# A change to a kernel

A Trainium2 kernel in raw Bass. Each change is traced through the code before it is run; then its result is given, and at the end why.

## The inputs

From the reference program:

~~~python
kernel_name = 'mk_adj_ffn_d1_adj_256_5d840a'
~~~

The reference program's inputs, by name, type and shape:

~~~text
x: float32 [4096, 256]
adj: int32 [4096, 4096]
L0_gnn_W: float32 [4, 256, 64]
L0_gnn_a: float32 [4, 128, 1]
L0_ffn_ln1_w: float32 [256]
L0_ffn_ln2_w: float32 [256]
L0_ffn_wq: float32 [256, 256]
L0_ffn_wk: float32 [128, 256]
L0_ffn_wv: float32 [128, 256]
L0_ffn_wo: float32 [256, 256]
L0_ffn_router_w: float32 [8, 256]
L0_ffn_w1: float32 [8, 682, 256]
L0_ffn_w2: float32 [8, 256, 682]
L0_ffn_w3: float32 [8, 682, 256]
~~~

## The kernel

This version passes the check below. Parts that the changes do not touch are left out, as marked.

~~~python
from contextlib import ExitStack
import numpy as np
import concourse.bass as bass
from concourse import mybir
P = 128
N = 4096
C = 256
KC = C // P
NT = N // P
CH = 512
NC = N // CH
TPC = CH // P
H = 4
D = C // H
DA = D + 1
PARTS = 3
GW = PARTS * DA
KV = 2
# ... lines 19 to 22 left out
MF = HID // P
MR = HID - MF * P
# ... lines 25 to 27 left out
TOK = 256
# ... lines 29 to 52 left out
    def sb(self, name, shape, dt=F32):
        return self.ctx.enter_context(self.nc.sbuf_tensor(name, shape, dt))
    def bank(self, name, dt=F32, banks=1):
        cols = banks * (512 if dt == F32 else 1024)
        return self.ctx.enter_context(self.nc.psum_tensor(name, [P, cols], dt))
    def sem(self, name):
        if not self.sems:
            self.ctx.callback(self.clear)
        self.sems.append(self.nc.alloc_semaphore(name=name))
        return self.sems[-1]
# ... lines 63 to 67 left out
        self.eng, self.sem, self.n = eng, sem, 0
# ... lines 69 to 72 left out
def spread(ap, axis, count):
    ap = ap.unsqueeze(axis)
    shape = list(ap.shape)
    shape[axis] = count
    return ap.to_broadcast(shape)
# ... lines 78 to 83 left out
    last = chain.eng.tensor_tensor(y, y, t, ALU.mult)
# ... lines 85 to 88 left out
def graph_prepare(nc, io, keep):
# ... lines 90 to 92 left out
    BW = TPC * H * DA
    GROUPS = ((0, 1), (1, 3), (3, 5), (5, 7), (7, 8))
    GROUP_AFTER = {0: 1, 2: 2, 4: 3, 6: 4}
    with ExitStack() as ctx:
# ... lines 97 to 99 left out
        val = space[:].rearrange("p (b n d) -> p b n d", b=3, d=DA)
# ... lines 101 to 107 left out
        ident = m.sb("gp_ident", [P, P])
# ... lines 109 to 117 left out
        wh = m.sb("gp_wh", [P, NT, H, DA])
# ... lines 119 to 159 left out
        def _(sp):
# ... lines 161 to 167 left out
            sp.dma_start(ident[:], io["ident"]).then_inc(loaded, 16)
# ... lines 169 to 177 left out
        def _(pool):
            pool.memset(wh[:, :, :, D:DA], 1.0).then_inc(set_up, 1)
# ... lines 180 to 186 left out
        def _(pe):
# ... lines 188 to 195 left out
            def turn(unit):
# ... lines 197 to 199 left out
                for it in range(TPC):
                    for k in range(KC):
                        last = pe.transpose(ps_t[k][:, it * P:(it + 1) * P], xn[:, it, k * P:(k + 1) * P], ident[:])
# ... lines 203 to 221 left out
            pe.transpose(ps_r[:, 0:P], s1c.rearrange("p h t -> p (h t)"), ident[:]).then_inc(s1_turned, 1)
# ... lines 223 to 228 left out
        def _(act):
# ... lines 230 to 233 left out
            def keep_turned(unit):
# ... lines 235 to 237 left out
                for k in range(KC):
                    act.activation(xt[unit % 2][:, k, :], ps_t[k][:], ACT.Copy).then_inc(xt_kept, 1)
            def keep_rows(unit):
                for pair in range(2):
# ... lines 242 to 244 left out
                    act.activation(wh[:, of, :, 0:D], got[:, :, 0:C].rearrange("p b (h d) -> p b h d", h=H), ACT.Copy).then_inc(wh_kept, 1)
                    act.activation(keep.s[:, of, :, :], got[:, :, C:C + 2 * H].rearrange("p b (s h) -> p b s h", s=2), ACT.Copy).then_inc(s_kept, 1)
# ... lines 247 to 258 left out
            def part(i):
                n, e = i // 2, i % 2
                return (keep.ge, keep.gf)[e][:, n * TPC * H:(n + 1) * TPC * H, :]
            for i in range(BLOCKS + 1):
                if i < BLOCKS:
                    act.wait_ge(val_done, i + 1)
                    act.activation(part(i)[:, :, 0:DA], val[:, i % 3], ACT.Copy).then_inc(hi_done, 1)
                if i == 0:
# ... lines 267 to 270 left out
                    act.activation(rows, ps_r[:, 0:P], ACT.Copy).then_inc(rows_kept, 1)
                else:
                    act.wait_ge(rest_done, i)
                    act.activation(part(i - 1)[:, :, DA:2 * DA], val[:, (i - 1) % 3], ACT.Copy).then_inc(mid_done, 1)
        @block.vector
        def _(dve):
# ... lines 277 to 311 left out
            dve.tensor_tensor(d2, s2, spread(ca[:], 1, NT), ALU.subtract).then_inc(exps_in, 1)
            chain.step(dve.tensor_tensor(u, s1, spread(ca[:], 1, NT), ALU.add))
# ... lines 314 to 316 left out
            def part(i):
# ... lines 318 to 320 left out
            for i in range(BLOCKS + 2):
                if i < BLOCKS:
# ... lines 323 to 328 left out
                    dve.tensor_tensor(val[:, i % 3], wh[:, tiles, :, :].rearrange("p t h d -> p (t h) d"),
                                      spread((e2, f2)[e][:, tiles, :].rearrange("p t h -> p (t h)"), 2, DA), ALU.mult).then_inc(val_done, 1)
                if 1 <= i <= BLOCKS:
                    dve.wait_ge(hi_done, i)
                    dve.tensor_tensor(val[:, (i - 1) % 3], val[:, (i - 1) % 3], part(i - 1)[:, :, 0:DA], ALU.subtract).then_inc(rest_done, 1)
                if i >= 2:
                    dve.wait_ge(mid_done, i - 1)
                    dve.tensor_tensor(part(i - 2)[:, :, 2 * DA:3 * DA], val[:, (i - 2) % 3], part(i - 2)[:, :, DA:2 * DA], ALU.subtract).then_inc(lo_done, 1)
# ... lines 337 to 350 left out
def graph_attention(nc, io, keep):
# ... lines 352 to 366 left out
    with ExitStack() as ctx:
# ... lines 368 to 374 left out
        te = m.sb("ga_te", [P, TPC, 2, DA])
        lone = m.sb("ga_lone", [P, TPC, 1])
        den = m.sb("ga_den", [P, TPC, 1])
        acc = [m.bank(f"ga_acc{b}", F32, TPC) for b in range(2)]
# ... lines 379 to 392 left out
        def _(pool):
# ... lines 394 to 400 left out
        def _(sp):
# ... lines 402 to 419 left out
        def _(pe):
            with pe.Fori(0, NC) as c:
                for h in range(H):
                    pe.wait_ge(acc_free, c * H + (h + 1))
                    for n in range(QH):
                        for r, (mask, ready, used, g) in enumerate(((pos, pos_done, pos_used, keep.ge), (neg, neg_done, neg_used, keep.gf))):
                            pe.wait_ge(ready, c * (H * QH) + (h * QH + n + 1))
                            for j in range(QUAD):
                                jt = QUAD * n + j
                                for it in range(TPC):
                                    last = pe.matmul(acc[h % 2][:, it * 512 + r * GW:it * 512 + (r + 1) * GW],
                                                     mask[:, n % MASKS, j, it * P:(it + 1) * P], g[:, jt * H + h, :],
                                                     start=jt == 0 and r == 0, stop=jt == NT - 1, skip_group_check=True)
                            last.then_inc(used, 1)
        @block.scalar
        def _(act):
# ... lines 436 to 453 left out
        def _(dve):
            def tail(g, k):
                c, h = g // H, g % H
                parts = acc[h % 2][:].rearrange("p (i c) -> p i c", i=TPC)
# ... lines 458 to 466 left out
                elif k == 2:
                    dve.wait_ge(steps, before + 1)
                    dve.wait_ge(acc_free, g + 3)
                    ins = dve.tensor_tensor(te[:], te[:], spread(keep.ef[:, c * TPC:(c + 1) * TPC, h, :], 3, DA), ALU.mult)
                elif k < 7:
# ... lines 472 to 474 left out
                    elif k == 4:
                        ins = dve.tensor_scalar(lone[:], te[:, :, 0, D:DA], 0.0, None, ALU.is_equal)
                    elif k == 5:
                        ins = dve.tensor_tensor(den[:], te[:, :, 0, D:DA], lone[:], ALU.add)
# ... lines 479 to 518 left out
            def tails_at(g, n, half):
                if g > 0:
                    for k in TAIL_AT.get((n, half), ()):
                        tail(g - 1, k)
# ... lines 523 to 533 left out
            for k in range(7 + 2 * TPC):
                tail(HEADS - 1, k)
def products(pe, out, lhs, rhs, start=True, stop=True, shared=False):
    n = len(lhs)
    for k in range(n):
        (lh, ll), (rh, rl) = lhs[k], rhs[k]
        pe.matmul(out, lh, rh, start=start and k == 0, stop=False, skip_group_check=shared)
        pe.matmul(out, lh, rl, start=False, stop=False, skip_group_check=shared)
        last = pe.matmul(out, ll, rh, start=False, stop=stop and k == n - 1, skip_group_check=shared)
    return last
def project_qkv(nc, io, keep):
    with ExitStack() as ctx:
        m = Pool(nc, ctx)
        y = keep.y
        va, ident = keep.va, keep.ident
# ... lines 549 to 582 left out
        y_done = m.sem("pq_y_done")
# ... lines 584 to 612 left out
        def moved_before(c):
            return 16 * sum(moves(k) for k in range(c % 2, c, 2))
        @block.sync
        def _(sp):
            def load_trig(c, b):
                sp.dma_start(trig[b][:], io["trig"][:, :, bass.ds(c * CH, CH)]).then_inc(trig_in[b], 16)
            def chunk(c, b, last):
# ... lines 620 to 624 left out
                high, low = rh[b], rl[b]
                for j in range(3):
                    sp.wait_ge(rh_done, c * 3 + (j + 1))
                    sp.wait_ge(rl_done, c * 3 + (j + 1))
                    if j == 0 and c < EARLY:
                        for w in range(2):
# ... lines 631 to 633 left out
                            sp.dma_start(keep.qb[n][0:D, :].bitcast(F32), low[head, 0, :].bitcast(F32)).then_inc(moved[b], 16)
                    elif j < 2:
                        sp.dma_start(io["q_high"][j * P:(j + 1) * P, at], high[:, j, :].bitcast(F32)).then_inc(moved[b], 16)
                        sp.dma_start(io["q_low"][j * P:(j + 1) * P, at], low[:, j, :].bitcast(F32)).then_inc(moved[b], 16)
                    else:
                        sp.dma_start(keep.ks0[0:D, at].bitcast(F32), high[0:D, 2, :].bitcast(F32)).then_inc(moved[b], 16)
                        sp.dma_start(keep.ks0[D:P, at].bitcast(F32), low[0:D, 2, :].bitcast(F32)).then_inc(moved[b], 16)
                        sp.dma_start(keep.kb0[0:D, at].bitcast(F32), high[0:D, 2, :].bitcast(F32)).then_inc(moved[b], 16)
                        sp.dma_start(io["k_high"][D:P, at], high[D:P, 2, :].bitcast(F32)).then_inc(moved[b], 16)
                        sp.dma_start(io["k_low"][D:P, at], low[D:P, 2, :].bitcast(F32)).then_inc(moved[b], 16)
            for q in range(len(PIECES_X)):
                of = slice(*PIECES_X[q])
                sp.dma_start(y[:, of, :], io["out"][0:N, :].rearrange("(t p) f -> p t f", p=P)[:, of, :]).then_inc(x1_in[q], 16)
                if q == 0:
                    sp.dma_start(raw, io["w_qkv"].rearrange("(k p) o -> p k o", p=P)).then_inc(loaded, 16)
                    sp.dma_start(ln1[:], io["ln1"]).then_inc(loaded, 16)
                    sp.dma_start(ident[:], io["ident"]).then_inc(loaded, 16)
# ... lines 651 to 655 left out
        def _(pool):
            pool.memset(va[:, :, :, D:DA].bitcast(F32), 1.0).then_inc(ones_set, 1)
            pool.memset(va[:, :, :, DA + D:VW].bitcast(F32), 0.0).then_inc(ones_set, 1)
            pool.wait_ge(ones_set, 2)
            pool.memset(keep.kb0[D:DA, :].bitcast(F32), 1.0).then_inc(ones_set, 1)
            for tile, name in ((keep.identb, "ident"), (keep.late_k, "late_k"), (keep.late_q, "late_q")):
# ... lines 662 to 665 left out
        def _(act):
            def high_part(c, b):
                act.wait_ge(turned, c + 1)
                for k in range(KC):
                    act.activation(hh[b][:, k, :], ps_t[k][:], ACT.Copy, scale=ln1[:, k:k + 1]).then_inc(hh_done, 1)
            def normalise(c):
                for it in range(TPC):
                    t = bass.ds(c * TPC + it, 1)
                    act.activation(y[:, t, :], y[:, t, :], ACT.Identity, scale=rstd[:, t], bias=shift[:, t]).then_inc(y_done, 1)
                for it in range(TPC):
                    t = bass.ds(c * TPC + it, 1)
                    act.wait_ge(y_done, c * TPC + (it + 1))
                    act.activation(hn[:, it:it + 1, :], y[:, t, :], ACT.Copy, scale=rstd2[:, t]).then_inc(hn_done, 1)
# ... lines 679 to 685 left out
            def chunk(c, b, last):
# ... lines 687 to 690 left out
                for j in range(3):
# ... lines 692 to 695 left out
                    act.activation(rh[b][:, j, :], ta[:, j, :], ACT.Copy).then_inc(rh_done, 1)
                act.wait_ge(v_done, c + 1)
                act.activation(va[:, bass.ds(c * TPC, TPC), :, 0:D].rearrange("p t g d -> p (t g) d"),
                               ps_v[:].rearrange("p (t g d) -> p (t g) d", g=KV, d=D), ACT.Copy).then_inc(vh_done, 1)
            act.wait_ge(loaded, 16 * LOADS)
            act.activation(wh[:], raw, ACT.Copy).then_inc(wh_done, 1)
# ... lines 702 to 707 left out
        def _(pe):
            def turn(c):
                pe.wait_ge(hn_done, c * TPC + TPC)
                for k in range(KC):
                    for it in range(TPC):
                        last = pe.transpose(ps_t[k][:, it * P:(it + 1) * P], hn[:, it, k * P:(k + 1) * P], ident[:])
# ... lines 714 to 740 left out
        def _(dve):
# ... lines 742 to 747 left out
            def chunk(c, b, last):
# ... lines 749 to 757 left out
                    dve.wait_ge(tb_done, c * 3 + (j + 1))
                    dve.wait_ge(ta_done, c * 3 + (j + 1))
                    dve.tensor_tensor(ta[:, j, :], ta[:, j, :], tb[:, j, :], ALU.add).then_inc(rope_done, 1)
                    dve.wait_ge(rope_done, c * 3 + (j + 1))
                    dve.wait_ge(rh_done, c * 3 + (j + 1))
                    dve.tensor_tensor(rl[b][:, j, :], ta[:, j, :], rh[b][:, j, :].bitcast(F32), ALU.subtract).then_inc(rl_done, 1)
                dve.wait_ge(vh_done, c + 1)
                vt = va[:, bass.ds(c * TPC, TPC), :, :].rearrange("p t g d -> p (t g) d")
                dve.tensor_tensor(vt[:, :, DA:DA + D], ps_v[:].rearrange("p (t g d) -> p (t g) d", g=KV, d=D),
                                  vt[:, :, 0:D].bitcast(F32), ALU.subtract).then_inc(vl_done, 1)
            def stats(t):
                for q in range(len(PIECES_X)):
                    if t == PIECES_X[q][0]:
                        dve.wait_ge(x1_in[q], 16)
                dve.bn_stats(st[:, t, :], y[:, t, :]).then_inc(stats_done, 1)
            def scales(g):
                of = slice(*GROUPS[g])
                dve.wait_ge(stats_done, of.stop)
                layer_norm_tail(chain, st[:, of, :], mu[:, of], var[:, of], tmp[:, of], var_done, mean_square[:, of])
                inverse_root(chain, var[:, of], root[:, of], rstd[:, of], tmp[:, of], root_done, g + 1)
                chain.step(dve.scalar_tensor_tensor(shift[:, of], mu[:, of], -1.0, rstd[:, of], ALU.mult, ALU.mult))
                chain.step(dve.tensor_tensor(mean_square[:, of], mean_square[:, of], rstd[:, of], ALU.mult))
                chain.step(dve.tensor_tensor(mean_square[:, of], mean_square[:, of], rstd[:, of], ALU.mult))
                dve.tensor_scalar(mean_square[:, of], mean_square[:, of], 1e-6, None, ALU.add).then_inc(ms_done, 1)
                inverse_root(chain, mean_square[:, of], root[:, of], rstd2[:, of], tmp[:, of], root2_done, g + 1, scales_done)
            for t in range(GROUPS[0][1]):
                stats(t)
            scales(0)
            dve.wait_ge(loaded, 16 * LOADS)
            dve.wait_ge(wh_done, 1)
            dve.tensor_tensor(wl[:], raw, wh[:].bitcast(F32), ALU.subtract).then_inc(wl_done, 1)
            for t in range(GROUPS[0][1], NT // 2):
                stats(t)
            low_part(0, 0)
            for t in range(NT // 2, NT):
                stats(t)
            scales(1)
            run(dve, chunk)
def sequence_attention(nc, io, keep):
    QB = 6
    SCORES_AHEAD = 2
    SPREAD_AHEAD = 5
# ... lines 800 to 805 stand in the diff
    ROUNDS = [(0, c, b) for c in range(NC) for b in range(2)] + [(1, c, b) for c in reversed(range(NC)) for b in range(2)]
    R = len(ROUNDS)
    first = [(n, it, kc, CH if kc < c else (it + 1) * P) for n, (_, c, _) in enumerate(ROUNDS) for it in range(TPC) for kc in range(c + 1)]
    second = [(n, kt, max(0, kt - c * TPC) * P) for n, (_, c, _) in enumerate(ROUNDS) for kt in range((c + 1) * TPC)]
    T = len(second)
    begin = [next(t for t in range(T) if second[t][0] == n) for n in range(R)] + [T]
    spread_at = {max(0, begin[n] - SPREAD_AHEAD): n for n in range(1, R)}
    def first_plan():
        due = [max(0, begin[n] - MAXIMA_AHEAD) if n != 2 else begin[n] - SPREAD_AHEAD - 1 for n in range(R)]
        now, left, plan = begin[2], 0.0, []
        for t in range(T):
            left += max([(begin[n + 1] - now) / (due[n] - t + 1) for n in range(2, R) if begin[n + 1] > now] or [0])
            some = min(int(left + 1e-6), T - now)
            left -= some
            plan.append(range(now, now + some))
            now += some
        return plan
# ... lines 823 to 828 stand in the diff
        ones = m.sb("sa_ones", [P, DA], F32R)
        zeros = m.sb("sa_zeros", [P, RW])
        ks = [keep.ks0, m.sb("sa_ks1", [P, N], F32R)]
        kb = [keep.kb0, m.sb("sa_kb1", [DA, N], F32R)]
        va = [keep.va[:, :, g, :] for g in range(KV)]
        EARLY = len(keep.qa)
        qa = keep.qa + [m.sb(f"sa_qa{b}", [P, CH], F32R) for b in range(EARLY, QB)]
        qb = keep.qb + [m.sb(f"sa_qb{b}", [DA, CH], F32R) for b in range(EARLY, QB)]
# ... lines 837 to 845 stand in the diff
        ps_s = [m.bank(f"sa_ps_s{b}") for b in range(3)]
        ps_y = m.bank("sa_ps_y")
        ps_m = m.bank("sa_ps_m")
        ps_x = m.bank("sa_ps_x")
        ones_set = m.sem("sa_ones_set")
        zeros_set = m.sem("sa_zeros_set")
        blanked = m.sem("sa_blanked")
        k_in = [m.sem(f"sa_k_in{w}") for w in range(len(PIECES_KV))]
        kb_set = m.sem("sa_kb_set")
        q_in = [m.sem(f"sa_q_in{b}") for b in range(QB)]
        scored = [m.sem(f"sa_scored{b}") for b in range(2)]
        part_max = [m.sem(f"sa_part_max{b}") for b in range(2)]
        max_done = m.sem("sa_max_done")
        diag_done = m.sem("sa_diag_done")
        spread_done = m.sem("sa_spread_done")
        shift_done = m.sem("sa_shift_done")
        full_scored = m.sem("sa_full_scored")
        exp_done = m.sem("sa_exp_done")
# ... lines 864 to 871 stand in the diff
        block = ctx.enter_context(nc.Block())
        @block.sync
        def _(sp):
            def load_k(w):
                at = slice(PIECES_KV[w][0] * CH, PIECES_KV[w][1] * CH)
                sp.dma_start(ks[1][0:D, at].bitcast(F32), io["k_high"][D:P, at]).then_inc(k_in[w], 16)
                sp.dma_start(ks[1][D:P, at].bitcast(F32), io["k_low"][D:P, at]).then_inc(k_in[w], 16)
                sp.dma_start(kb[1][0:D, at].bitcast(F32), io["k_high"][D:P, at]).then_inc(k_in[w], 16)
            def load_q(n):
                g, c, b = ROUNDS[n]
                head, at = slice((2 * g + b) * D, (2 * g + b + 1) * D), slice(c * CH, (c + 1) * CH)
                sp.dma_start(qa[n % QB][0:D, :].bitcast(F32), io["q_high"][head, at]).then_inc(q_in[n % QB], 16)
                sp.dma_start(qa[n % QB][D:P, :].bitcast(F32), io["q_high"][head, at]).then_inc(q_in[n % QB], 16)
                sp.dma_start(qb[n % QB][0:D, :].bitcast(F32), io["q_low"][head, at]).then_inc(q_in[n % QB], 16)
            for n in range(EARLY, QB):
                load_q(n)
            for n, (g, c, b) in enumerate(ROUNDS):
                if n == 4:
                    for w in range(len(PIECES_KV)):
                        load_k(w)
                sp.wait_ge(y_done, n + 1)
                col = (2 * g + b) * D
                sp.dma_start(io["ya"][c * CH:(c + 1) * CH, col:col + D].rearrange("(t p) d -> p t d", p=P), yo[n % 2][:]).then_inc(stored[n % 2], 16)
                if n + QB < R:
                    sp.wait_ge(p_used, begin[n + 1])
                    load_q(n + QB)
                if n in BLANKED_AT:
                    if n == BLANKED_AT.start:
                        sp.wait_ge(zeros_set, 1)
                    at = (n - BLANKED_AT.start) * BLANK
                    sp.dma_start(io["sorted_rows"][at:at + BLANK, :].rearrange("(p r) f -> p r f", p=P), spread(zeros[:], 1, BLANK // P)).then_inc(blanked, 16)
                if n == PREFETCHED_AT:
                    for tile, name in ((keep.wr, "w_r"), (keep.wo, "w_o"), (keep.ln2, "ln2"), (keep.plan, "plan")):
                        src = io[name].rearrange("(k p) o -> p k o", p=P) if name in ("w_r", "w_o") else io[name]
                        sp.dma_start(tile[:], src).then_inc(keep.loaded, 16)
                    for i in range(3):
                        c = NC - 1 - i
                        for b in range(2):
                            sp.wait_ge(stored[b], 16 * (ROUNDS.index((1, c, b)) // 2 + 1))
                        sp.dma_start(keep.ya[i][:], io["ya"][c * CH:(c + 1) * CH, :].rearrange("(t p) f -> p t f", p=P)).then_inc(keep.ya_in[i], 16)
            for b in range(2):
                sp.wait_ge(stored[b], 8 * R)
            sp.wait_ge(blanked, 16 * len(BLANKED_AT))
        @block.gpsimd
        def _(pool):
            pool.memset(ones[:].bitcast(F32), 1.0).then_inc(ones_set, 1)
            def diagonals(n):
                pool.wait_ge(max_done, n + 1)
                if n >= 2:
                    pool.wait_ge(spread_done, n - 1)
# ... lines 922 to 936 stand in the diff
                if f == begin[n]:
                    if n >= EARLY:
                        pe.wait_ge(q_in[n % QB], 48 * (n // QB + (1 if n % QB >= EARLY else 0)))
                    if g == 1:
                        pe.wait_ge(kb_set, 1)
                        for w, (lo, hi) in enumerate(PIECES_KV):
                            if lo <= c:
                                pe.wait_ge(k_in[w], 48)
                if f >= 2:
                    pe.wait_ge(part_max[f % 2], f // 2)
                ps = ps_n[f % 2]
                last = pe.matmul(ps[:, 0:cols], qa[n % QB][:, it * P:(it + 1) * P], ks[g][:, kc * CH:kc * CH + cols],
                                 start=True, stop=kc < c)
                if kc == c:
                    last = pe.matmul(ps[:, cols - P:cols], identb[:], late_k[:], start=False, stop=True)
                last.then_inc(scored[f % 2], 1)
            def spread_shift(n):
                pe.wait_ge(diag_done, TPC * (n + 1))
                if n > 0:
                    pe.wait_ge(shift_done, n)
                for it in range(TPC):
                    last = pe.matmul(ps_m[0:DA, it * P:(it + 1) * P], ones[:], dg[n % 2][:, it, :], start=True, stop=True)
                last.then_inc(spread_done, 1)
            def scores(t):
                n, kt, lo = second[t]
                g, c, _ = ROUNDS[n]
                if t == begin[n]:
                    pe.wait_ge(shift_done, n + 1)
                ps, keys = ps_s[t % 3], slice(kt * P, (kt + 1) * P)
                pe.matmul(ps[:, lo:CH], ks[g][:, keys], qa[n % QB][:, lo:CH], start=True, stop=False)
                last = pe.matmul(ps[:, lo:CH], kb[g][:, keys], qb[n % QB][:, lo:CH], start=False, stop=kt < c * TPC)
                if kt >= c * TPC:
                    last = pe.matmul(ps[:, lo:lo + P], identb[:], late_q[:], start=False, stop=True)
                last.then_inc(full_scored, 1)
            def weigh_high(t):
                n, kt, lo = second[t]
                g = ROUNDS[n][0]
# ... lines 974 to 994 stand in the diff
                    first_pass(f)
                if n == 0:
                    spread_shift(0)
            for t in range(SCORES_AHEAD):
                scores(t)
            for t in range(T):
                n = second[t][0]
                if t > 0:
                    weigh_low(t - 1)
                if t in spread_at:
                    spread_shift(spread_at[t])
                if t + SCORES_AHEAD < T:
                    scores(t + SCORES_AHEAD)
                for f in plan[t]:
                    first_pass(f)
                weigh_high(t)
                if n > 0 and t == begin[n] + 1:
                    turn_back(n - 1)
            weigh_low(T - 1)
            turn_back(R - 1)
        @block.scalar
        def _(act):
            def keep_shift(n):
                act.wait_ge(spread_done, n + 1)
                if n >= QB:
                    act.wait_ge(p_used, begin[n - QB + 1])
                act.activation(qb[n % QB][D:DA, :], ps_m[D:DA, :], ACT.Copy).then_inc(shift_done, 1)
            def keep_sums(n):
# ... lines 1023 to 1029 stand in the diff
                act.wait_ge(full_scored, t + 1)
                act.activation(ps_s[t % 3][:, lo:CH], ps_s[t % 3][:, lo:CH], ACT.Exp, scale=D ** -0.5).then_inc(exp_done, 1)
                if t - 1 in spread_at:
                    keep_shift(spread_at[t - 1])
                if n > 0 and t == begin[n] + 1:
                    keep_sums(n - 1)
# ... lines 1036 to 1043 stand in the diff
                n, it, kc, cols = first[f]
                dve.wait_ge(scored[f % 2], f // 2 + 1)
                dve.tensor_reduce(mx[n % 2][:, it, kc:kc + 1], ps_n[f % 2][:, 0:cols], AX.X, ALU.max).then_inc(part_max[f % 2], 1)
                if f in closes:
                    for w in range(2):
                        dve.wait_ge(part_max[w], (f + 2 - w) // 2)
                    if n >= 2:
# ... lines 1051 to 1074 stand in the diff
    GROUPS = tuple((i,) for i in range(NC))
    G = len(GROUPS)
    closes = {chunks[-1]: g for g, chunks in enumerate(GROUPS)}
    def group_tiles(g):
        return slice(GROUPS[g][0] * TPC, (GROUPS[g][-1] + 1) * TPC)
    def size(g):
        return len(GROUPS[g]) * TPC
    def chunk_at(i):
        return NC - 1 - i
    MOST = max(size(g) for g in range(G))
    with ExitStack() as ctx:
        m = Pool(nc, ctx)
        y = keep.y
        ident, wo, wr, ln2, plan, ya, ya_in, loaded = (keep.ident, keep.wo, keep.wr, keep.ln2, keep.plan, keep.ya, keep.ya_in,
                                                       keep.loaded)
        woh = m.sb("jr_woh", [P, KC, C], F32R)
        wol = m.sb("jr_wol", [P, KC, C], F32R)
        wrh = m.sb("jr_wrh", [P, KC, E], F32R)
        wrl = m.sb("jr_wrl", [P, KC, E], F32R)
        before = m.sb("jr_before", [P, P], BF16)
        ones = m.sb("jr_ones", [P, P], BF16)
        pads = m.sb("jr_pads", [P, TT, RW])
        ah = [m.sb(f"jr_ah{b}", [P, KC, CH], F32R) for b in range(2)]
        al = [m.sb(f"jr_al{b}", [P, KC, CH], F32R) for b in range(2)]
        h2h = m.sb("jr_h2h", [P, KC, CH], F32R)
        h2l = m.sb("jr_h2l", [P, KC, CH], F32R)
        hn = m.sb("jr_hn", [P, NT, RW])
        junk = m.sb("jr_junk", [P, TPC, C])
        sq = m.sb("jr_sq", [P, NT])
        var = m.sb("jr_var", [P, NT])
        r2 = m.sb("jr_r2", [P, NT])
        root = m.sb("jr_root", [P, NT])
        tmp = m.sb("jr_tmp", [P, NT])
        lt = m.sb("jr_lt", [E, CH])
        lg = m.sb("jr_lg", [P, NT, E])
        w8 = m.sb("jr_w8", [P, MOST, E])
        one = m.sb("jr_one", [P, MOST])
        most = m.sb("jr_most", [P, MOST])
        total = m.sb("jr_total", [P, MOST])
        top = m.sb("jr_top", [P, MOST])
        pick = m.sb("jr_pick", [P, MOST, E])
        picks = m.sb("jr_picks", [P, 2, MOST, E])
        both = m.sb("jr_both", [P, 2, MOST, E])
        chosen = m.sb("jr_chosen", [P, NT, E], BF16)
        sofar = m.sb("jr_sofar", [P, E])
        added = m.sb("jr_added", [P, E])
# ... lines 1121 to 1137 left out
        ps_y = m.bank("jr_ps_y", F32, 2)
# ... lines 1139 to 1151 left out
        y_turned = m.sem("jr_y_turned")
# ... lines 1153 to 1179 left out
        def _(sp):
# ... lines 1181 to 1191 left out
        def _(pool):
# ... lines 1193 to 1220 left out
        def _(pe):
            def turn_ya(c):
# ... lines 1223 to 1225 left out
                for k in range(KC):
                    for it in range(TPC):
                        last = pe.transpose(ps_a[:, k * CH + it * P:k * CH + (it + 1) * P], ya[c % 3][:, it, k * P:(k + 1) * P], ident[:])
                last.then_inc(ya_turned, 1)
            def join(c):
# ... lines 1231 to 1234 left out
                for it in range(TPC):
                    tok = slice(it * P, (it + 1) * P)
                    last = products(pe, ps_y[:, it * C:(it + 1) * C], [(ah[c % 2][:, k, tok], al[c % 2][:, k, tok]) for k in range(KC)],
                                    [(woh[:, k, :], wol[:, k, :]) for k in range(KC)])
                last.then_inc(joined, 1)
            def turn_y(c):
# ... lines 1241 to 1243 left out
                for k in range(KC):
                    for it in range(TPC):
                        last = pe.transpose(ps_h[:, k * CH + it * P:k * CH + (it + 1) * P], y[:, chunk_at(c) * TPC + it, k * P:(k + 1) * P], ident[:])
                last.then_inc(y_turned, 1)
# ... lines 1248 to 1254 left out
            def turn_scores(c):
                pe.wait_ge(lt_kept, c + 1)
                for it in range(TPC):
                    last = pe.transpose(ps_l[:, it * E:(it + 1) * E], lt[:, it * P:(it + 1) * P], ident[0:E, 0:E])
                last.then_inc(lt_turned, 1)
            def rank(g):
# ... lines 1261 to 1266 left out
                for i in range(n - 1):
                    last = pe.matmul(out[:, i + 1:n, :], ones[:], spread(chosen[:, first + i, :], 1, n - 1 - i), start=False,
                                     stop=g == 0 and i == n - 2)
                if g > 0:
                    last = pe.matmul(out, ones[:], spread(sofar_b[g - 1][:], 1, n), start=False, stop=True)
# ... lines 1272 to 1296 left out
        def _(act):
            act.wait_ge(loaded, 16 * LOADS)
            act.activation(woh[:], wo[:], ACT.Copy).then_inc(high_done, 1)
            act.activation(wrh[:], wr[:], ACT.Copy).then_inc(high_done, 1)
            def high_part(c):
# ... lines 1302 to 1304 left out
                act.activation(ah[c % 2][:].rearrange("p k n -> p (k n)"), ps_a[:], ACT.Copy).then_inc(ah_done, 1)
            def keep_scores(c):
# ... lines 1307 to 1309 left out
                act.activation(lt[:], ps_l[0:E, :], ACT.Copy).then_inc(lt_kept, 1)
# ... lines 1311 to 1318 left out
            def high_rows(c):
                act.wait_ge(y_turned, c + 1)
                if c > 0:
                    act.wait_ge(scored, c)
                for k in range(KC):
                    act.activation(h2h[:, k, :], ps_h[:, k * CH:(k + 1) * CH], ACT.Copy, scale=ln2[:, k:k + 1]).then_inc(h2h_done, 1)
# ... lines 1325 to 1330 left out
            def rows(g):
                act.wait_ge(r2_done, g + 1)
                act.wait_ge(set_up, 3)
                for t in range(group_tiles(g).start, group_tiles(g).stop):
                    last = act.activation(hn[:, t, 0:C], y[:, chunk_at(t // TPC) * TPC + t % TPC, :], ACT.Copy, scale=r2[:, t:t + 1])
# ... lines 1336 to 1355 left out
            act.activation(keep.wh[0][:], keep.raw[0][:], ACT.Copy).then_inc(expert_high, 1)
        @block.vector
        def _(dve):
# ... lines 1359 to 1367 left out
            def add(c):
                dve.wait_ge(joined, c + 1)
                yt = y[:, chunk_at(c) * TPC:(chunk_at(c) + 1) * TPC, :]
                dve.tensor_tensor(yt, yt, ps_y[:].rearrange("p (t f) -> p t f", f=C), ALU.add).then_inc(y2_done, 1)
# ... lines 1372 to 1379 left out
            def best(g, weights, out):
                n, rank = size(g), spread(plan[:, RANK], 1, size(g))
                chain.step(dve.tensor_tensor(pick[:, 0:n], weights, spread(most[:, 0:n], 2, E), ALU.is_equal))
                chain.step(dve.tensor_tensor(pick[:, 0:n], pick[:, 0:n], rank, ALU.mult))
                chain.step(dve.tensor_reduce(one[:, 0:n], pick[:, 0:n], AX.X, ALU.max))
                chain.step(dve.tensor_tensor(out, spread(one[:, 0:n], 2, E), rank, ALU.is_equal))
# ... lines 1386 to 1388 left out
            def scale_scores(g):
# ... lines 1390 to 1398 left out
                chain.step(dve.tensor_tensor(lg[:, at, :], lg[:, at, :], spread(r2[:, at], 2, E), ALU.mult))
                chain.step(dve.tensor_reduce(most[:, 0:n], lg[:, at, :], AX.X, ALU.max))
            def choose(g):
# ... lines 1402 to 1404 left out
                dve.tensor_tensor(lg[:, at, :], lg[:, at, :], spread(most[:, 0:n], 2, E), ALU.subtract).then_inc(shifted, 1)
# ... lines 1406 to 1410 left out
                chain.step(dve.tensor_reduce(added[:], pick[:, 0:n].rearrange("p t e -> p e t"), AX.X, ALU.add))
                chain.step(dve.tensor_tensor(sofar[:], sofar[:], added[:], ALU.add))
                dve.tensor_copy(sofar_b[g][:], sofar[:]).then_inc(chosen_done, 1)
            def weigh(g):
                at, n = group_tiles(g), size(g)
                dve.wait_ge(exps_done, g + 1)
                chain.step(dve.tensor_reduce(total[:, 0:n], lg[:, at, :], AX.X, ALU.add))
                chain.step(dve.tensor_tensor(w8[:, 0:n], lg[:, at, :], pick[:, 0:n], ALU.mult))
                chain.step(dve.tensor_reduce(one[:, 0:n], w8[:, 0:n], AX.X, ALU.add))
                chain.step(dve.scalar_tensor_tensor(one[:, 0:n], total[:, 0:n], 1e-9, one[:, 0:n], ALU.mult, ALU.add))
                chain.step(dve.reciprocal(one[:, 0:n], one[:, 0:n]))
                dve.tensor_tensor(hn[:, at, C:C + E], w8[:, 0:n], spread(one[:, 0:n], 2, E), ALU.mult).then_inc(weights_done, 1)
                dve.wait_ge(weights_done, g + 1)
            def put(g):
                n = size(g)
                dve.wait_ge(ranked, g + 1)
                chain.step(dve.tensor_tensor(old[:, 0:n], ps_r[:, 0:n * E].rearrange("p (t e) -> p t e", e=E),
                                             spread(plan[:, REGION], 1, n), ALU.add))
                chain.step(dve.tensor_tensor(both[:, :, 0:n], picks[:, :, 0:n], spread(old[:, 0:n], 1, 2), ALU.mult))
# ... lines 1430 to 1459 left out
            chain.step(dve.tensor_tensor(over[:], spread(count[:], 2, NS), spread(plan[:, EDGES], 1, E), ALU.is_gt))
            chain.step(dve.tensor_reduce(slots[:], over[:], AX.X, ALU.add))
            chain.step(dve.tensor_tensor(sums[:], spread(slots[:], 1, E), plan[:, UPTO].rearrange("p (a b) -> p a b", b=E), ALU.mult))
            chain.step(dve.tensor_reduce(end[:], sums[:], AX.X, ALU.add))
            chain.step(dve.tensor_tensor(ended[:], spread(end[:], 1, SLOTS), spread(plan[:, SLOT], 2, E), ALU.is_le))
# ... lines 1465 to 1468 left out
            chain.step(dve.tensor_tensor(keep.own[:], spread(owner[:], 2, E), spread(plan[:, EXPERT], 1, SLOTS), ALU.is_equal))
# ... lines 1470 to 1472 left out
            chain.step(dve.tensor_tensor(ended[:], keep.own[:], spread(begun[:], 1, SLOTS), ALU.mult))
            chain.step(dve.tensor_reduce(base[:], ended[:], AX.X, ALU.add))
            chain.step(dve.tensor_tensor(ended[:], keep.own[:], spread(count[:], 1, SLOTS), ALU.mult))
# ... lines 1476 to 1478 left out
            chain.step(dve.tensor_tensor(valid[:], spread(room[:], 1, TT), spread(plan[:, PAD], 2, SLOTS), ALU.is_gt))
            chain.step(dve.scalar_tensor_tensor(valid[:], spread(base[:], 1, TT), -float(E * N), valid[:], ALU.add, ALU.mult))
            dve.scalar_tensor_tensor(keep.rows_at[:], valid[:], float(E * N), spread(plan[:, PAD], 2, SLOTS), ALU.add, ALU.add).then_inc(rows_known, 1)
# ... lines 1482 to 1488 left out
def experts(nc, io, keep):
# ... lines 1490 to 1493 left out
    BOTH = 64 + MR
    with ExitStack() as ctx:
        m = Pool(nc, ctx)
        ident, ln2 = keep.ident, keep.ln2
# ... lines 1498 to 1504 left out
        ph = [m.sb(f"ex_ph{b}", [P, 2, TOK], F32R) for b in range(3)]
        pl = [m.sb(f"ex_pl{b}", [P, 2, TOK], F32R) for b in range(3)]
# ... lines 1507 to 1510 left out
        ps_x = [m.bank(f"ex_ps_x{k}") for k in range(KC)]
# ... lines 1512 to 1525 left out
        ph_done = m.sem("ex_ph_done")
# ... lines 1527 to 1531 left out
        assert MT % 2 == 0
        def cols(mt):
            return P if mt < MF else 64 + MR
        def up_weights(w, j):
            first, last = 2 * j, 2 * j + 1
            lo, hi = first * 2 * P, last * 2 * P + (2 * P if last < MF else 64 + MR)
            return w[:, 0:KC * UPW].rearrange("p (k c) -> p k c", k=KC)[:, :, lo:hi]
# ... lines 1539 to 1543 left out
        def _(pool):
# ... lines 1545 to 1577 left out
        def _(pe):
            def turn(s):
# ... lines 1580 to 1582 left out
                for k in range(KC):
                    for it in range(TT):
                        last = pe.transpose(ps_x[k][:, it * P:(it + 1) * P], rows[s % RB][:, it, k * P:(k + 1) * P], ident[:])
# ... lines 1586 to 1605 left out
            def down(u):
# ... lines 1607 to 1613 left out
                for half in range(2):
                    mt = 2 * j + half
                    at = KC * UPW + mt * C
                    for it in range(TT):
                        tok, to = slice(it * P, (it + 1) * P), ps_o[:, it * C:(it + 1) * C]
                        if mt < MF:
                            last = products(pe, to, [(ph[u % 3][:, half, tok], pl[u % 3][:, half, tok])],
                                            [(keep.wh[b][:, at:at + C], keep.wl[b][:, at:at + C])], start=mt == 0 and it == 0, stop=False, shared=True)
                        else:
                            pe.matmul(to, ph[u % 3][:, half, tok], keep.wh[b][:, at:at + C], start=False, stop=False, skip_group_check=True)
                            last = pe.matmul(to, ph[u % 3][:, half, tok], keep.wl[b][:, at:at + C], start=False, stop=True, skip_group_check=True)
# ... lines 1625 to 1636 left out
        def _(act):
            def split_rows(s):
                act.wait_ge(turned, s + 1)
                for k in range(KC):
                    act.activation(xh[s % 2][:, k, :], ps_x[k][:, 0:TOK], ACT.Copy, scale=ln2[:, k:k + 1]).then_inc(xh_done, 1)
# ... lines 1642 to 1649 left out
            def high_part(u):
# ... lines 1651 to 1653 left out
                act.activation(ph[u % 3][:], prod[u % 2][:], ACT.Copy).then_inc(ph_done, 1)
            def split_weights(s, j):
# ... lines 1656 to 1660 left out
                act.activation(up_weights(keep.wh[b], j), up_weights(keep.raw[b], j), ACT.Copy).then_inc(high_split, 1)
                act.activation(down_weights(keep.wh[b], j), down_weights(keep.raw[b], j), ACT.Copy).then_inc(high_split, 1)
            def keep_out(s):
# ... lines 1664 to 1667 left out
                for it in range(TT):
                    act.activation(out[s % 2][:, it, :], ps_o[:, it * C:(it + 1) * C], ACT.Copy,
# ... lines 1670 to 1688 left out
        def _(dve):
            def split_rows(s):
                for k in range(KC):
                    dve.wait_ge(xh_done, s * KC + (k + 1))
                    last = dve.scalar_tensor_tensor(xl[s % 2][:, k, :], ps_x[k][:, 0:TOK], ln2[:, k:k + 1],
# ... lines 1694 to 1696 left out
                dve.tensor_tensor(mine[:], rows[s % RB][:, :, C:C + E], spread(keep.own[:, s, :], 1, TT), ALU.mult).then_inc(mine_done, 1)
# ... lines 1698 to 1711 left out
            def low_part(u):
                dve.wait_ge(ph_done, u + 1)
                if 2 * (u % UNITS) + 1 < MF:
                    dve.tensor_tensor(pl[u % 3][:], prod[u % 2][:], ph[u % 3][:].bitcast(F32), ALU.subtract).then_inc(pl_done, 1)
                else:
                    dve.tensor_tensor(pl[u % 3][:, 0, :], prod[u % 2][:, 0, :], ph[u % 3][:, 0, :].bitcast(F32), ALU.subtract)
                    low = ph[u % 3][64:BOTH, 1, :]
                    dve.tensor_tensor(low, prod[u % 2][64:BOTH, 1, :], low.bitcast(F32), ALU.subtract).then_inc(pl_done, 1)
# ... lines 1720 to 1746 left out
def build(nc, io):
# ... lines 1748 to 1761 left out
    with ExitStack() as ctx:
        g = Pool(nc, ctx)
        keep.y = g.sb("y", [P, NT, C])
        keep.ident = g.sb("ident_kept", [P, P])
# ... lines 1766 to 1776 left out
        with ExitStack() as attention:
            s = Pool(nc, attention)
            keep.va = s.sb("values", [P, NT, KV, VW], F32R)
            keep.ks0 = s.sb("keys_a", [P, N], F32R)
            keep.kb0 = s.sb("keys_b", [DA, N], F32R)
            keep.qa = [s.sb(f"queries_a{b}", [P, CH], F32R) for b in range(4)]
            keep.qb = [s.sb(f"queries_b{b}", [DA, CH], F32R) for b in range(4)]
# ... lines 1784 to 1797 left out
def lay_out(inputs):
# ... lines 1799 to 1803 left out
    wq, wk, wv = (given("L0_ffn_" + n).T for n in ("wq", "wk", "wv"))
# ... lines 1805 to 1826 left out
    cos, sin = np.cos(emb).T, np.sin(emb).T
# ... lines 1828 to 1839 left out
    arrays = {
        "x": given("x"),
        "adj": given("adj").T.reshape(NT, P, NC, CH).transpose(2, 1, 0, 3),
# ... lines 1843 to 1846 left out
        "ln1": given("L0_ffn_ln1_w").reshape(KC, P).T,
        "ln2": given("L0_ffn_ln2_w").reshape(KC, P).T,
        "w_o": given("L0_ffn_wo").T,
        "w_r": given("L0_ffn_router_w").T,
        "w_experts": w_experts.reshape(E * P, EW),
        "ident": np.eye(P, dtype=np.float32),
# ... lines 1853 to 1869 left out
~~~

## The check

Each version is built for the chip and then run in the instruction-level simulator with its race detector on. The run must end, and the outputs must be finite and agree with the reference within bounds. A version can fail by a data race, a semaphore race, a deadlock, NaN or inf, wrong values, a read of memory that it has not written, or a refusal by the build. The simulator fills memory that was never written with NaN and refuses most reads of bytes that still belong to an earlier tile. The race detector takes semaphore waits and drains, with what follows from them, as order. Queue order serves between TensorE's matmuls and transposes, except in the row-tile case below; on another engine it does not order a compute instruction's write after an earlier compute instruction's read, whatever the distance. It also counts as data races, when nothing orders them, two engines on one PSUM bank and 32-partition quadrant, reads included; two matmuls from different row tiles of one tiling mode into one bank and quadrant; and two Pool instructions in which different Q7 cores both read or both write the same 16 partitions, the cores being counted from each operand's start partition. A wait on an engine's compute instruction covers its earlier compute instructions. Most reads of SBUF or PSUM bytes last written under another tensor's name are refused, padding included.

## Change 1, to the kernel above

~~~diff
--- before.py
+++ after.py
@@ -800,6 +800,7 @@
     MAXIMA_AHEAD = 9
     BLANKED_AT = range(8, 24)
     PREFETCHED_AT = 26
+    ONE_PASS_OF = 3
     ONES_AFTER = 8
     BLANK = E * N // len(BLANKED_AT)
     PIECES_KV = ((0, 1), (1, 2), (2, 4), (4, 8))
@@ -823,6 +824,11 @@
     plan = first_plan()
     assert plan[-1].stop == T
     closes = {begin[n + 1] - 1: n for n in range(R)}
+    one_pass = [lo == 0 and kt % ONE_PASS_OF == 0 for _, kt, lo in second]
+    passes_to = [sum(one_pass[:t + 1]) for t in range(T)]
+    adds_to = [sum(one_pass[s] and s not in begin for s in range(t + 1)) for t in range(T)]
+    diagonals_at = {max(0, begin[n] - MAXIMA_AHEAD + 1) if n != 2 else begin[n] - SPREAD_AHEAD - 1: n for n in range(2, R)}
+    assert len(diagonals_at) == R - 2
     with ExitStack() as ctx:
         m = Pool(nc, ctx)
         identb, ident, late_k, late_q = keep.identb, keep.ident, keep.late_k, keep.late_q
@@ -837,9 +843,14 @@
         mx = [m.sb(f"sa_mx{b}", [P, TPC, NC]) for b in range(2)]
         m4 = [m.sb(f"sa_m4{b}", [P, TPC]) for b in range(2)]
         dg = [m.sb(f"sa_dg{b}", [P, TPC, P], F32R) for b in range(2)]
-        ph = [m.sb(f"sa_ph{b}", [P, CH], F32R) for b in range(3)]
+        ph = [m.sb(f"sa_ph{b}", [P, CH], F32R) for b in range(4)]
         pl = [m.sb(f"sa_pl{b}", [P, CH], F32R) for b in range(3)]
-        ysb = m.sb("sa_ysb", [DA, CH])
+        acc = m.sb("sa_acc", [P, CH])
+        part = [m.sb(f"sa_part{b}", [P, CH]) for b in range(2)]
+        tail = [m.sb(f"sa_tail{b}", [P, CH], F32R) for b in range(2)]
+        to_last = m.sb("sa_to_last", [P, DA], F32R)
+        total = m.sb("sa_total", [P, TPC, D])
+        ysb = m.sb("sa_ysb", [P, CH])
         rec = m.sb("sa_rec", [P, TPC])
         yo = [m.sb(f"sa_yo{b}", [P, TPC, D]) for b in range(2)]
         ps_n = [m.bank(f"sa_ps_n{b}") for b in range(2)]
@@ -864,8 +875,13 @@
         ph_done = m.sem("sa_ph_done")
         pl_done = m.sem("sa_pl_done")
         p_used = m.sem("sa_p_used")
+        scaled = m.sem("sa_scaled")
+        added = m.sem("sa_added")
+        last_set = m.sem("sa_last_set")
         y_kept = m.sem("sa_y_kept")
         y_turned = m.sem("sa_y_turned")
+        total_kept = m.sem("sa_total_kept")
+        total_done = m.sem("sa_total_done")
         rec_done = m.sem("sa_rec_done")
         y_done = m.sem("sa_y_done")
         stored = [m.sem(f"sa_stored{b}") for b in range(2)]
@@ -922,15 +938,37 @@
                 for it in range(TPC):
                     pool.tensor_scalar(dg[n % 2][:, it, :], ident[:], m4[n % 2][:, it:it + 1], -1.0, ALU.mult, ALU.mult).then_inc(diag_done, 1)
             pool.wait_ge(ones_set, 1)
-            for n in range(R):
+            def add_last(t):
+                n, kt, _ = second[t]
+                low = va[ROUNDS[n][0]][:, kt, 2 * DA - 2:2 * DA - 1].bitcast(F32)
+                weights, i = ph[t % 4][:].bitcast(F32), passes_to[t] - 1
+                is_first, is_last = t == begin[n], not any(one_pass[t + 1:begin[n + 1]])
+                to = tail[n % 2] if is_last else acc
+                if is_first and n >= 2:
+                    pool.wait_ge(p_used, begin[n - 1])
+                if i > 0:
+                    pool.wait_ge(scaled, i)
+                    pool.wait_ge(added, adds_to[t - 1])
+                pool.wait_ge(ph_done, t + 1)
+                pool.tensor_scalar(to[:] if is_first else part[i % 2][:], weights, low, 1.0, ALU.mult, ALU.mult).then_inc(scaled, 1)
+                if not is_first:
+                    pool.wait_ge(scaled, i + 1)
+                    pool.tensor_tensor(to[:], part[i % 2][:], acc[:], ALU.add).then_inc(added, 1)
+            for n in range(2):
                 diagonals(n)
-                if n == ONES_AFTER:
-                    pool.wait_ge(diag_done, TPC * (n + 1))
-                    pool.memset(kb[1][D:DA, :].bitcast(F32), 1.0).then_inc(kb_set, 1)
-                    pool.wait_ge(kb_set, 1)
+            for t in range(T):
+                if one_pass[t]:
+                    add_last(t)
+                if t in diagonals_at:
+                    diagonals(diagonals_at[t])
+                    if diagonals_at[t] == ONES_AFTER:
+                        pool.wait_ge(diag_done, TPC * (ONES_AFTER + 1))
+                        pool.memset(kb[1][D:DA, :].bitcast(F32), 1.0).then_inc(kb_set, 1)
+                        pool.wait_ge(kb_set, 1)
         @block.tensor
         def _(pe):
             pe.wait_ge(ones_set, 1)
+            pe.wait_ge(last_set, 2)
             def first_pass(f):
                 n, it, kc, cols = first[f]
                 g, c, _ = ROUNDS[n]
@@ -974,21 +1012,28 @@
                 if t == begin[n] and n > 0:
                     pe.wait_ge(y_kept, n)
                 pe.wait_ge(ph_done, t + 1)
+                if one_pass[t]:
+                    pe.matmul(ps_y[:, lo:CH], va[g][:, kt, 0:P], ph[t % 4][:, lo:CH], start=t == begin[n], stop=False, skip_group_check=True)
+                    return
                 out = ps_y[0:DA, lo:CH]
-                pe.matmul(out, va[g][:, kt, 0:DA], ph[t % 3][:, lo:CH], start=t == begin[n], stop=False)
-                pe.matmul(out, va[g][:, kt, DA:2 * DA], ph[t % 3][:, lo:CH], start=False, stop=False)
+                pe.matmul(out, va[g][:, kt, 0:DA], ph[t % 4][:, lo:CH], start=False, stop=False, skip_group_check=True)
+                pe.matmul(out, va[g][:, kt, DA:2 * DA], ph[t % 4][:, lo:CH], start=False, stop=False, skip_group_check=True)
             def weigh_low(t):
                 n, kt, lo = second[t]
                 g = ROUNDS[n][0]
+                if t + 1 == begin[n + 1]:
+                    pe.wait_ge(scaled, passes_to[t])
+                    pe.wait_ge(added, adds_to[t])
+                    pe.matmul(ps_y[0:DA, :], to_last[:], tail[n % 2][:], start=False, stop=False, skip_group_check=True)
                 pe.wait_ge(pl_done, t + 1)
                 pe.matmul(ps_y[0:DA, lo:CH], va[g][:, kt, 0:DA], pl[t % 3][:, lo:CH], start=False,
-                          stop=t + 1 == begin[n + 1]).then_inc(p_used, 1)
+                          stop=t + 1 == begin[n + 1], skip_group_check=True).then_inc(p_used, 1)
             def turn_back(n):
                 pe.wait_ge(y_kept, n + 1)
                 if n > 0:
                     pe.wait_ge(y_done, n)
                 for it in range(TPC):
-                    last = pe.transpose(ps_x[:, it * DA:(it + 1) * DA], ysb[:, it * P:(it + 1) * P], ident[0:DA, 0:DA])
+                    last = pe.transpose(ps_x[:, it * P:(it + 1) * P], ysb[:, it * P:(it + 1) * P], ident[:])
                 last.then_inc(y_turned, 1)
             for n in range(2):
                 for f in range(begin[n], begin[n + 1]):
@@ -1023,7 +1068,12 @@
                 act.wait_ge(p_used, begin[n + 1])
                 if n > 0:
                     act.wait_ge(y_turned, n)
-                act.activation(ysb[:], ps_y[0:DA, :], ACT.Copy).then_inc(y_kept, 1)
+                act.activation(ysb[:], ps_y[:], ACT.Copy).then_inc(y_kept, 1)
+            def keep_total(n):
+                act.wait_ge(y_turned, n + 1)
+                if n > 0:
+                    act.wait_ge(y_done, n)
+                act.activation(total[:], ps_x[:].rearrange("p (t d) -> p t d", d=P)[:, :, 0:D], ACT.Copy).then_inc(total_kept, 1)
             keep_shift(0)
             for t in range(T):
                 n, kt, lo = second[t]
@@ -1036,8 +1086,13 @@
                 act.wait_ge(exp_done, t + 1)
                 if t >= 3:
                     act.wait_ge(p_used, t - 2)
-                act.activation(ph[t % 3][:, lo:CH], ps_s[t % 3][:, lo:CH], ACT.Copy).then_inc(ph_done, 1)
+                if t >= 4:
+                    act.wait_ge(scaled, passes_to[t - 4])
+                act.activation(ph[t % 4][:, lo:CH], ps_s[t % 3][:, lo:CH], ACT.Copy).then_inc(ph_done, 1)
+                if n > 0 and t == begin[n] + 2:
+                    keep_total(n - 1)
             keep_sums(R - 1)
+            keep_total(R - 1)
         @block.vector
         def _(dve):
             def maximum(f):
@@ -1051,24 +1106,29 @@
                         dve.wait_ge(diag_done, TPC * (n - 1))
                     dve.tensor_reduce(m4[n % 2][:], mx[n % 2][:, :, 0:ROUNDS[n][1] + 1], AX.X, ALU.max).then_inc(max_done, 1)
             def finish(n):
-                dve.wait_ge(y_turned, n + 1)
-                px = ps_x[:, 0:TPC * DA].rearrange("p (t d) -> p t d", d=DA)
+                dve.wait_ge(total_kept, n + 1)
+                px = ps_x[:].rearrange("p (t d) -> p t d", d=P)
                 dve.reciprocal(rec[:].unsqueeze(2), px[:, :, D:DA]).then_inc(rec_done, 1)
+                dve.tensor_tensor(total[:, :, 0:D - 1], total[:, :, 0:D - 1], px[:, :, DA:P], ALU.add).then_inc(total_done, 1)
                 dve.wait_ge(rec_done, n + 1)
+                dve.wait_ge(total_done, n + 1)
                 if n >= 2:
                     dve.wait_ge(stored[n % 2], 16 * (n // 2))
-                dve.tensor_tensor(yo[n % 2][:], px[:, :, 0:D], spread(rec[:], 2, D), ALU.mult).then_inc(y_done, 1)
+                dve.tensor_tensor(yo[n % 2][:], total[:], spread(rec[:], 2, D), ALU.mult).then_inc(y_done, 1)
             dve.memset(zeros[:], 0.0).then_inc(zeros_set, 1)
+            dve.memset(to_last[:].bitcast(F32), 0.0).then_inc(last_set, 1)
+            dve.wait_ge(last_set, 1)
+            dve.memset(to_last[:, D - 1:D].bitcast(F32), 1.0).then_inc(last_set, 1)
             for f in range(begin[2]):
                 maximum(f)
             for t in range(T):
                 n, kt, lo = second[t]
                 dve.wait_ge(ph_done, t + 1)
-                dve.tensor_tensor(pl[t % 3][:, lo:CH], ps_s[t % 3][:, lo:CH], ph[t % 3][:, lo:CH].bitcast(F32),
+                dve.tensor_tensor(pl[t % 3][:, lo:CH], ps_s[t % 3][:, lo:CH], ph[t % 4][:, lo:CH].bitcast(F32),
                                   ALU.subtract).then_inc(pl_done, 1)
                 for f in plan[t]:
                     maximum(f)
-                if n > 0 and t == begin[n] + 2:
+                if n > 0 and t == begin[n] + 3:
                     finish(n - 1)
             finish(R - 1)
 def join_and_route(nc, io, keep):
~~~

### Trace

1. Hunks in order.
- Constants: `ONE_PASS_OF = 3`.
- Plans: `one_pass`, `passes_to`, `adds_to`, `diagonals_at`.
- Buffers: `ph` goes from 3 to 4; new `acc`, `part`, `tail`, `to_last`, `total`; `ysb` becomes [P, CH].
- Semaphores: `scaled`, `added`, `last_set`, `total_kept`, `total_done`.
- Pool: `add_last` interleaved with `diagonals`.
- PE: a 128-column product on one-pass steps, a `to_last` product at round end, and transposes of all 128 rows.
- ACT: whole `ps_y` copy, `keep_total`, an extra wait on `scaled`.
- DVE: `to_last` setup, `finish` using `total`, one step later.

2. Algebra. D=64, DA=65. A row of `va` holds high in 0:64, one at 64, low in 65:129. `va[g][:, kt, 0:P]` gives rows 0..63 high, row 64 the sum, rows 65..127 low columns 0..62. The missing low column 63 sits at 128 = `2 * DA - 2`, exactly Pool's `low`. `to_last` has ones in column 63 only, so the partition sum of `tail` lands in row 63. `finish` adds `px[:, :, DA:P]` (63 columns) to `total[:, :, 0:D - 1]` (63). Other steps put low directly in rows 0..64. Nothing is missing or counted twice.

3. PSUM bits on `ps_y`. At `t == begin[n]`, kt=0 and lo=0, so it is always one-pass and `start=True` covers all 128 rows and 512 columns. Later 65-row writes without start add in their rows and do not alter rows 65..127. One-pass steps need lo==0: in c=3 they are kt 0, 3, 6, 9, 12, all full width. The final `stop` covers only rows 0:DA, but `skip_group_check=True` is given, and the Trainium skill's PSUM page says the last flag has no observable effect.

4. Is `acc`/`part`/`tail` ordered on Pool? t=0: i=0, first and last of round 0 (kt 1..3 have lo>0), so `tail[0]` is written directly and `scaled`=1. Round 2 (c=1, t=8..15): one-pass at kt 0 and 3. t=8: i=2, waits `p_used` >= 4 and `scaled` 2, writes `acc`. t=11: i=3, waits `scaled` 3, writes `part[1]`, waits `scaled` 4, adds into `tail[0]`, `added`=1. `adds_to[11]`=1. Round 3 starts at t=16, i=4: `wait_ge(added, adds_to[15])`=1 orders the new `acc` write after the earlier read. The same wait covers `part` reuse. Every overwrite has a semaphore.

5. `tail` against PE. Round n's matmul precedes the `p_used` increment of the last `weigh_low`. Pool waits `p_used >= begin[n - 1]`, all of round n-2, before touching `tail[n % 2]`. PE waits `scaled` and `added` to the counts at t. Both directions hold.

6. `ph[t % 4]`. ACT at t rewrites the tile of t-4. PE and DVE reads: `p_used` t-2 means weigh_low(t-3) finished, which itself waited for `pl_done`. Pool's read: `scaled >= passes_to[t - 4]`. `pl` and `ps_s` stay on %3, and `pl` still hangs off `p_used` t-2.

7. Can Pool's queue order deadlock? `begin` = 0, 4, 8, 16, 24, 36, 48, 64, 80... diagonals(2) sits after t=2; its maxima are due by iteration 2 and PE needs it at 3. For n=3 it sits at 8, due 7, spread at 11. Generally it is at begin[n]-8, after maxima due at begin[n]-9 and before the spread at begin[n]-5. Reaching maxima iteration u needs `scaled` only up to u-4, which lies before the diagonals. `spread_done` n-1 comes from begin[n-2]-5, earlier still. For the last rounds the positions are T-16 and T-12, distinct.

8. Could a maximum close so early that its `diag_done` TPC*(n-1) is ahead of Pool? The due points (2,16), (7,24), (15,36), (27,48), (39,64), (55,80) give slopes near 1 to 1.6, so rounds close only a few steps early. diagonals(n-2) sits at begin[n-2]-8, at least 8 below begin[n]-8. n=4 closes near 15 and needs diagonals(2) at 2. No cycle.

9. The round-end chain. PE turn_back(n-1) is at begin[n]+1, ACT keep_total at begin[n]+2 after its `ph`, DVE finish at begin[n]+3. keep_total waits `y_done` of the earlier round, from begin[n-1]+3 <= begin[n]-1 on DVE. Last rounds: begin[R-1]+3 = T-1 exists, then finish(R-1) follows `keep_total(R - 1)`. `load_q` is a step later but many iterations ahead of its use. It ends.

10. `ps_x` bank. PE writes after `y_done`; ACT reads after `y_turned`; DVE reads after `total_kept`. The next PE write again waits `y_done`, issued after `rec_done` and `total_done`. `rec` rewrite: `total_kept` follows `y_turned`, which follows `y_done` of the previous round, so the read before it is closed. `total` rewrite waits `y_done` directly.

11. The Pool memset of `kb[1][D:DA, :]` starts at partition 64, so its core is counted differently from the 128-partition writes. `pool.wait_ge(diag_done, TPC * (ONES_AFTER + 1))` covers the earlier `add_last` instructions too, as diagonals come after them, and `kb_set` guards the following ones. The pairing is ordered.

12. Operands. Pool touches only SBUF. `low` is a [P,1] fp32 view and 1.0 an immediate. `tail` is written as F32R, as `dg` is. `to_last` is memset, awaited, column 63 memset, and PE waits `last_set` 2. DVE's add has one PSUM input. `low` was written by the `vl_done` subtraction under the same tensor `values`. `ident[:]` is 128x128, matching `ysb`. `ysb` row 65 and up come from a `ps_y` fully started.

13. Space. Growth is 2048+2048+4096+4096+260+1024 = 13572 bytes. Printed tensors: y and ident 33280; va 33280; keys 65536; queries 24576; ones, zeros, mx, m4 about 1604; dg 4096; ph and pl 14336; acc, part, tail 10240; to_last and total 1284; ysb, rec, yo 4112. That is 192344. Three `ya` tiles (about 12288), `wo` 2048 and small constants bring it near 209000, against about 212,800. The exact shapes of `keep.plan` and others are left out, so the total cannot be closed exactly; it appears to fit.

14. Weighing. No ordering or arithmetic fault was found. The riskiest new access is Pool's late read of `ph`, closed by `act.wait_ge(scaled, passes_to[t - 4])`; the `tail` reuse is closed by `pool.wait_ge(p_used, begin[n - 1])`. What remains is the unseen part of the space sum. The forecast is a pass.

Verdict before the run: it passes the check (chance of passing: 83 in 100).

### Result

The version passed the check. It also gave the right result on a Trainium2 chip.

## Why change 1 passed

A near version failed with a data race:

~~~text
PsumBankConflict: PSUM bank conflict (core 0): Activation READ(sa_ps_x) and the earlier DVE READ(sa_ps_x) both use PSUM bank 7, partitions 0-31, and nothing orders them: the earlier instruction is DVE instruction #2670 and engine Activation is only synchronized with DVE instructions through #2669.
Prior Instruction I-21748 : DVE Reciprocal wait:S[sa_y_turned]>=32 out=[dt.float32@sa_rec_set:[[4, 128], [1, 4]]] in=[dt.float32@sa_ps_x_set+64:[[512, 128], [128, 4]]]  update:S[sa_rec_done]++1
[cut]
~~~

From that version to this one:

~~~diff
--- before.py
+++ after.py
@@ -1107,8 +1107,7 @@
                     dve.tensor_reduce(m4[n % 2][:], mx[n % 2][:, :, 0:ROUNDS[n][1] + 1], AX.X, ALU.max).then_inc(max_done, 1)
             def finish(n):
-                dve.wait_ge(y_turned, n + 1)
+                dve.wait_ge(total_kept, n + 1)
                 px = ps_x[:].rearrange("p (t d) -> p t d", d=P)
                 dve.reciprocal(rec[:].unsqueeze(2), px[:, :, D:DA]).then_inc(rec_done, 1)
-                dve.wait_ge(total_kept, n + 1)
                 dve.tensor_tensor(total[:, :, 0:D - 1], total[:, :, 0:D - 1], px[:, :, DA:P], ALU.add).then_inc(total_done, 1)
                 dve.wait_ge(rec_done, n + 1)
~~~

The weakest place is `ps_x`, which two engines now read for the same round. ACT's `keep_total` copies columns 0:D of each 128-column block of `ps_x` into `total`, and DVE's `finish` takes the reciprocal of its sum column and adds its low columns. Neither writes the bank, but the Trainium skill's PSUM page counts reads against reads as a collision on one bank and 32-partition quadrant.

In this version `dve.wait_ge(total_kept, n + 1)` stands before `dve.reciprocal`, so every DVE read of the bank follows ACT's read. ACT's next copy waits for `y_done` of the earlier round and for `y_turned`, which covers the opposite order.

In the near version `finish` began with `dve.wait_ge(y_turned, n + 1)` and reached `total_kept` only after the reciprocal. ACT's copy was released by the same `y_turned`, so for the last round, where `finish(R - 1)` follows the loop, the two reads were unordered. In the earlier rounds `dve.wait_ge(ph_done, t + 1)` at `t == begin[n] + 3` waits for an ACT instruction issued after `keep_total(n - 1)`, which still ordered them. The message names exactly this: the DVE Reciprocal waiting on `sa_y_turned` >= 32, which is n = 31, the last round, against an Activation READ of `sa_ps_x` in bank 7. Activation was synchronized only through DVE #2669, one instruction before #2670. `total` itself was ordered in both versions, because the add already stood behind `total_kept`.

The rule comes from the message and the PSUM page. The near version on a chip was not run.

The trace in hindsight. The forecast was right. Step 10 decided it: "ACT reads after `y_turned`; DVE reads after `total_kept`" is the ordering that the near version lacks for its last reciprocal. Step 14 ranked the late read of `ph` as the riskiest access and did not single out this bank.

Step 8 gives slopes only between six due points; the first stretch, from 8 to 16 by t = 2, asks (16 - 8) / 3, about 2.67 per iteration, which it does not mention.

Step 13 rested on left-out lines: 33280 bytes for `va` assumes a `VW` of 130 that is not printed, the 1604 assumes an unprinted `RW`, and the `ya` shapes are inferred from how the tiles are loaded and read. Its sum of 192344 adds up, and the successful build settles the doubt about space.

To carry over. When a change makes a second engine read a PSUM bank, check that every read of that bank, not just the use of the copied result, waits for the other engine's read, since two reads on one bank and quadrant also collide.
